# A change to a kernel

A Trainium2 kernel in Tile for eight cores. Each change is traced through the code before it is run; then its result is given, and at the end why.

## The inputs

From the reference program:

~~~python
kernel_name = 'mk_xattn_ffn_d1_seqx_r8_0d5e2b'
~~~

The reference program's inputs, by name, type and shape, before any split over the cores:

~~~text
x: bfloat16 [4, 256, 256]
ctx_512: bfloat16 [4, 256, 64]
L0_xattn_W_k: bfloat16 [64, 64]
L0_xattn_b_k: bfloat16 [64]
L0_xattn_ln_gamma: bfloat16 [256]
L0_xattn_ln_beta: bfloat16 [256]
L0_ffn_router_w: bfloat16 [32, 256]
L0_ffn_router_b: bfloat16 [32]
L0_ffn_gate_w: bfloat16 [32, 192, 256]
L0_ffn_up_w: bfloat16 [32, 192, 256]
L0_ffn_down_w: bfloat16 [32, 256, 192]
L0_ffn_shared_gate_w: bfloat16 [192, 256]
L0_ffn_shared_up_w: bfloat16 [192, 256]
L0_ffn_shared_down_w: bfloat16 [256, 192]
~~~

## The kernel

This version passes the check below.

~~~python
from concourse import mybir
import concourse.bass as bass
from concourse import replica_groups as rg
F32 = mybir.dt.float32
BF16 = mybir.dt.bfloat16
U32 = mybir.dt.uint32
ACT = mybir.ActivationFunctionType
ALU = mybir.AluOpType
AX = mybir.AxisListType
CAP = 40
N = 8 * CAP
def input_shard_spec():
    return {
        "x": (("core_a", "core_b"), "hbm", None),
        "ctx_512": (("core_a", "core_b"), None, None),
    }
def kernel(tc, ins, outs):
    nc = tc.nc
    with (
        tc.sbuf_pool(name="sb", bufs=1) as sb,
        tc.psum_pool(name="ps", bufs=1) as pp,
        tc.psum_pool(name="pa", bufs=1) as pa,
        tc.manual_schedule(),
    ):
        body(tc, nc, ins, outs, sb, pp, pa)
def body(tc, nc, ins, outs, sb, pp, pa):
    V, S, G, T = nc.vector, nc.scalar, nc.gpsimd, nc.tensor
    def bank(k, dtype=F32):
        return pp.tile([128, 512 if dtype == F32 else 1024], dtype, name=f"b{k}", tag=f"b{k}")
    def tile(name, shape, dtype=BF16):
        return sb.tile(shape, dtype, name=name)
    send = [tile(f"send{j}", [128, 8, 2, CAP]) for j in range(4)]
    recv = [tile(f"recv{j}", [128, 8, 2, CAP]) for j in range(4)]
    rs = [tile(f"rs{j}", [128, 2, 256]) for j in range(4)]
    qs = [tile(f"qs{j}", [128, 2, 256]) for j in range(4)]
    rt = [tile(f"rt{j}", [128, 256]) for j in range(2)]
    qt = [tile(f"qt{j}", [128, 256]) for j in range(2)]
    fin = tile("fin", [128, 256])
    every = tile("every", [128, 8, 256])
    x = tile("x", [128, 256])
    ctx = tile("ctx", [128, 2, 128])
    wk = tile("wk", [128, 128])
    rw = tile("rw", [32, 256])
    gam = tile("gam", [128, 256])
    bet = tile("bet", [128, 256])
    rb = tile("rb", [128, 32])
    n0 = tile("n0", [128, 4, 256])
    n1 = tile("n1", [128, 4, 256])
    n2 = tile("n2", [128, 4, 256])
    nd = tile("nd", [128, 2, 4, 192])
    ndt = tile("ndt", [128, 2, 4, 64])
    s0 = tile("s0", [128, 256])
    s1 = tile("s1", [128, 256])
    s2 = tile("s2", [128, 256])
    sd = tile("sd", [128, 2, 192])
    idle = tile("idle", [128, 384])
    act_t = [tile(f"at{j}", [128, 2 * N]) for j in range(2)]
    act_m = [tile(f"am{j}", [128, 384]) for j in range(2)]
    sat = tile("sat", [128, 128])
    rhl = tile("rhl", [128, 256])
    cen = tile("cen", [128, 2, 256])
    ident = tile("ident", [128, 128])
    upper = tile("upper", [128, 128])
    slot = tile("slot", [128, CAP, 8])
    ctxc = tile("ctxc", [128, 2, 128])
    ones = tile("ones", [128, 32])
    ncap = tile("ncap", [32, 1], F32)
    over = tile("over", [32, 32], F32)
    flag = tile("flag", [32, 1], F32)
    V.memset(idle[:].bitcast(U32), 0)
    V.memset(wk[:].bitcast(U32), 0)
    pid = nc.sync.partition_id()
    S.dma_start(out=ctx[:, :, 0:64], in_=ins["ctx_512"][0].rearrange("(c p) d -> p c d", p=128))
    S.dma_start(out=x[:], in_=ins["x"][0])
    S.dma_start(out=wk[0:64, 0:64], in_=ins["L0_xattn_W_k"][:, :])
    S.preload_act_table_set("natural_log_exp_and_others")
    es = bass.ds(pid * 4, 4)
    gw, uw, dw = ins["L0_ffn_gate_w"], ins["L0_ffn_up_w"], ins["L0_ffn_down_w"]
    nc.sync.dma_start(out=n0[:], in_=gw[es, 0:128, :].rearrange("e i h -> i e h"))
    nc.sync.dma_start(out=gam[:], in_=ins["L0_xattn_ln_gamma"][:].unsqueeze(0).to_broadcast([128, 256]))
    nc.sync.dma_start(out=rw[:], in_=ins["L0_ffn_router_w"][:, :])
    nc.sync.dma_start(out=n1[:], in_=uw[es, 0:128, :].rearrange("e i h -> i e h"))
    nc.sync.dma_start(out=n2[0:64], in_=gw[es, 128:192, :].rearrange("e i h -> i e h"))
    nc.sync.dma_start(out=n2[64:128], in_=uw[es, 128:192, :].rearrange("e i h -> i e h"))
    nc.sync.dma_start(out=bet[:], in_=ins["L0_xattn_ln_beta"][:].unsqueeze(0).to_broadcast([128, 256]))
    nc.sync.dma_start(out=rb[:], in_=ins["L0_ffn_router_b"][:].unsqueeze(0).to_broadcast([128, 32]))
    sgw, suw, sdw = ins["L0_ffn_shared_gate_w"], ins["L0_ffn_shared_up_w"], ins["L0_ffn_shared_down_w"]
    for c in range(2):
        nc.sync.dma_start(out=nd[:, c], in_=dw[es, c * 128 : (c + 1) * 128, :].rearrange("e p i -> p e i"))
    nc.sync.dma_start(out=s0[:], in_=sgw[0:128, :])
    nc.sync.dma_start(out=s1[:], in_=suw[0:128, :])
    nc.sync.dma_start(out=s2[0:64], in_=sgw[128:192, :])
    nc.sync.dma_start(out=s2[64:128], in_=suw[128:192, :])
    nc.sync.dma_start(out=sd[:], in_=sdw[:, :].rearrange("(c p) i -> p c i", p=128))
    V.memset(cen[:], -1.0 / 256)
    V.memset(ctx[:, :, 64:128], 0.0)
    V.memset(ident[:].bitcast(U32), 0)
    V.memset(upper[:], 1.0)
    V.memset(ctxc[:].bitcast(U32), 0)
    G.affine_select(
        out=cen[:], in_=cen[:], compare_op=ALU.not_equal, fill=255.0 / 256, base=0,
        pattern=[[128, 2], [-1, 256]], channel_multiplier=1,
    )
    G.affine_select(
        out=ident[:], in_=ident[:], compare_op=ALU.not_equal, fill=1.0, base=0,
        pattern=[[-1, 128]], channel_multiplier=1,
    )
    V.memset(rhl[64:128].bitcast(U32), 0)
    for j in range(2):
        V.memset(act_t[j][:].bitcast(U32), 0)
    V.memset(sat[:].bitcast(U32), 0)
    V.memset(ones[:], 1.0)
    V.memset(ncap[:], -float(CAP))
    V.memset(act_m[0][:, N:384], 0.0)
    V.memset(act_m[1][:, 0:64], 0.0)
    G.memset(every[:, 1:8, :].bitcast(U32), 0)
    coll = tc.collective(
        replica_groups=[list(range(8))],
        shared_outs=[t[:] for t in recv + qs + qt] + [every[:]],
        sems=13,
    )
    with coll as cc:
        sems = list(cc.sems)
        G.affine_select(
            out=upper[:], in_=upper[:], compare_op=ALU.is_gt, fill=0.0, base=0,
            pattern=[[1, 128]], channel_multiplier=-1,
        )
        G.iota(
            slot[:], pattern=[[1, CAP], [0, 8]], base=1, channel_multiplier=0, allow_small_or_imprecise_dtypes=True
        )
        wps = [pa.tile([128, 512], F32, name="acc", tag="acc")]
        def warm(n, cols=128):
            for _ in range(n):
                T.matmul(wps[0][:, 0:cols], lhsT=idle[:, 0:128], rhs=idle[:, 0:cols], start=True, stop=True,
                         skip_group_check=True)
        warm(5, 384)
        ps_t = bank(0)
        for c in range(2):
            T.matmul(ps_t[:, 0:256], lhsT=ctx[:, c, :], rhs=cen[:, c, :], start=c == 0, stop=c == 1)
        ps_c = bank(1)
        for o in range(2):
            for c in range(2):
                T.matmul(
                    ps_c[:, o * 64 : o * 64 + 64], lhsT=cen[:, c, o * 128 : (o + 1) * 128],
                    rhs=ctx[:, c, 0:64], start=c == 0, stop=c == 1,
                )
        ps_x = bank(2, BF16)
        for c in range(2):
            T.transpose(ps_x[:, c * 128 : (c + 1) * 128], x[:, c * 128 : (c + 1) * 128], ident[:])
        ps_g = bank(3)
        T.matmul(ps_g[:, 0:128], lhsT=wk[:], rhs=wk[:], start=True, stop=True)
        warm(2)
        st = tile("st", [128, 6], F32)
        mv = tile("mv", [128, 2], F32)
        eps = tile("eps", [128, 1], F32)
        v0 = tile("v0", [128, 1], F32)
        m2 = tile("m2", [128, 1], F32)
        xc = tile("xc", [128, 256], F32)
        rst = tile("rst", [32, 6], F32)
        rmv = tile("rmv", [32, 2], F32)
        rwc = tile("rwc", [32, 256], F32)
        ctxT = tile("ctxT", [128, 256])
        gm = tile("gm", [128, 128])
        xT = tile("xT", [128, 2, 128])
        V.bn_stats(out=st[:], in_=x[:])
        S.copy(out=ctxT[:], in_=ps_t[:, 0:256])
        V.tensor_copy(out=ctxc[:, :, 0:64], in_=ps_c[:, 0:128].rearrange("p (o d) -> p o d", o=2))
        V.tensor_copy(out=xT[:], in_=ps_x[:, 0:256].rearrange("p (c t) -> p c t", c=2))
        S.copy(out=gm[:], in_=ps_g[:, 0:128])
        ps_a = bank(4)
        for c in range(2):
            T.matmul(ps_a[:, 0:128], lhsT=ctxc[:, c, :], rhs=xT[:, c, :], start=c == 0, stop=c == 1)
        ps_h = [bank(5), bank(6)]
        for k in range(2):
            T.matmul(ps_h[k][:, 0:256], lhsT=gm[:], rhs=ctxT[:], start=True, stop=True)
        hT = [tile(f"hT{k}", [128, 256]) for k in range(2)]
        xa = tile("xa", [128, 128])
        V.tensor_copy(out=xa[:], in_=ps_a[:, 0:128])
        V.bn_aggr(out=mv[:], in_=st[:])
        S.copy(out=hT[0][:], in_=ps_h[0][:, 0:256])
        V.scalar_tensor_tensor(
            out=hT[1][:], in0=ps_h[1][:, 0:256], scalar=16.0, in1=gam[:], op0=ALU.mult, op1=ALU.mult
        )
        warm(2)
        ps_s = [bank(0), bank(1)]
        for k in range(2):
            T.matmul(ps_s[k][:, 0:256], lhsT=xa[:], rhs=hT[k][:], start=True, stop=True)
        V.bn_stats(out=rst[:], in_=rw[:])
        V.bn_aggr(out=rmv[:], in_=rst[:])
        V.tensor_scalar(out=rwc[:], in0=rw[:], scalar1=rmv[:, 0:1], scalar2=16.0, op0=ALU.subtract, op1=ALU.mult)
        V.tensor_copy(out=rhl[0:32], in_=rwc[:])
        G.tensor_scalar(out=eps[:], in0=mv[:, 1:2], scalar1=1e-5, scalar2=256.0 * 256.0 * 1e-6, op0=ALU.add, op1=ALU.mult)
        G.tensor_scalar(
            out=v0[:], in0=mv[:, 1:2], scalar1=256.0, scalar2=256.0 * 1e-5 + 1.0 / 256, op0=ALU.mult, op1=ALU.add
        )
        G.tensor_scalar(out=m2[:], in0=mv[:, 0:1], scalar1=1.0 / 256, scalar2=None, op0=ALU.add)
        sq = tile("sq", [128, 256])
        ss = tile("ss", [128, 2], F32)
        lv = tile("lv", [128, 2], F32)
        rstd = tile("rstd", [128, 2], F32)
        S.activation(out=sq[:], in_=ps_s[0][:, 0:256], func=ACT.Square, accum_out=ss[:, 0:1])
        S.activation(out=lv[:, 0:1], in_=ss[:, 0:1], func=ACT.Ln, bias=eps[:], scale=1.0)
        S.activation(out=rstd[:, 0:1], in_=lv[:, 0:1], func=ACT.Exp, scale=-0.5)
        G.tensor_scalar(out=xc[:], in0=x[:], scalar1=m2[:], scalar2=None, op0=ALU.subtract)
        G.tensor_tensor(out=rhl[32:64], in0=rwc[:], in1=rhl[0:32], op=ALU.subtract)
        guT = [[tile(f"guT{j}{c}", [128, 384]) for c in range(2)] for j in range(4)]
        sguT = [tile(f"sguT{c}", [128, 384]) for c in range(2)]
        def gate_up_t(ps, srcs):
            for m, src in enumerate(srcs):
                for c in range(2):
                    o = (c * 3 + m) * 128
                    T.transpose(ps[:, o : o + 128], src[:, c * 128 : (c + 1) * 128], ident[:])
        def gate_up_copy(copy, dst, ps, cs=(0, 1)):
            for c in cs:
                copy(out=dst[c][:], in_=ps[:, c * 384 : (c + 1) * 384])
        pgu = {}
        def expert_w(j, ps):
            pgu[j] = ps
            gate_up_t(pgu[j], [n[:, j, :] for n in (n0, n1, n2)])
        expert_w(0, bank(2, BF16))
        gate_up_copy(S.copy, guT[0], pgu[0])
        expert_w(1, bank(4, BF16))
        expert_w(2, bank(5, BF16))
        warm(2)
        ps_r = bank(3, BF16)
        for c in range(2):
            T.transpose(ps_r[:, c * 128 : (c + 1) * 128], rhl[:, c * 128 : (c + 1) * 128], ident[:])
        warm(2)
        lg = tile("lg", [128, 256], F32)
        V.scalar_tensor_tensor(
            out=lg[:], in0=ps_s[1][:, 0:256], scalar=rstd[:, 0:1], in1=bet[:], op0=ALU.mult, op1=ALU.add
        )
        nmax = tile("nmax", [128, 1], F32)
        V.tensor_reduce(out=nmax[:], in_=lg[:], axis=AX.X, op=ALU.max, negate=True)
        ex = tile("ex", [128, 256])
        es_ = tile("esum", [128, 1], F32)
        S.activation(out=ex[:], in_=lg[:], func=ACT.Exp, bias=nmax[:], scale=1.0, accum_out=es_[:])
        rT = tile("rT", [128, 2, 64])
        V.tensor_copy(
            out=rT[:], in_=ps_r[:, 0:256].rearrange("p (c k) -> p c k", c=2)[:, :, 0:64]
        )
        gate_up_copy(V.tensor_copy, guT[1], pgu[1], (0,))
        ps_l = bank(6)
        for c in range(2):
            for k in range(2):
                T.matmul(
                    ps_l[:, 0:32], lhsT=xT[:, c, :], rhs=rT[:, c, k * 32 : (k + 1) * 32],
                    start=c + k == 0, stop=c + k == 2,
                )
        lx = tile("lx", [128, 32], F32)
        rsum = tile("rsum", [128, 1], F32)
        ps_e = bank(0, BF16)
        for c in range(2):
            T.transpose(ps_e[:, c * 128 : (c + 1) * 128], ex[:, c * 128 : (c + 1) * 128], ident[:])
        dT = [tile("dT0", [128, 4, 256]), tile("dT1", [128, 2, 256])]
        sdT = tile("sdT", [128, 2, 256])
        def down_t(ps, k, j):
            for c in range(2):
                T.transpose(ps[:, k * 256 + c * 128 : k * 256 + c * 128 + 128], nd[:, c, j, 0:128], ident[:])
        warm(6)
        S.activation(out=sq[:], in_=ex[:], func=ACT.Square, accum_out=ss[:, 1:2])
        eT = tile("eT", [128, 2, 128])
        S.copy(out=eT[:], in_=ps_e[:, 0:256].rearrange("p (c t) -> p c t", c=2))
        sx = tile("sx", [128, 1], F32)
        t1 = tile("t1", [128, 1], F32)
        y = tile("y", [128, 256], F32)
        V.reciprocal(out=rsum[:], in_=es_[:])
        V.scalar_tensor_tensor(
            out=lg[:], in0=ex[:], scalar=2.0, in1=xc[:], op0=ALU.mult, op1=ALU.mult, accum_out=sx[:]
        )
        G.tensor_scalar(out=y[:], in0=ex[:], scalar1=rsum[:], scalar2=None, op0=ALU.mult)
        G.tensor_tensor(out=y[:], in0=y[:], in1=xc[:], op=ALU.add)
        V.scalar_tensor_tensor(out=t1[:], in0=ss[:, 1:2], scalar=rsum[:], in1=sx[:], op0=ALU.mult, op1=ALU.add)
        V.tensor_copy(out=lx[:], in_=ps_l[:, 0:32])
        gate_up_copy(V.tensor_copy, guT[1], pgu[1], (1,))
        S.activation(out=lv[:, 1:2], in_=t1[:], func=ACT.Ln, bias=v0[:], scale=rsum[:])
        S.activation(out=rstd[:, 1:2], in_=lv[:, 1:2], func=ACT.Exp, scale=-0.5)
        S.preload_act_table(ACT.Silu)
        ps_la = bank(1)
        for c in range(2):
            for k in range(2):
                T.matmul(
                    ps_la[:, 0:32], lhsT=eT[:, c, :], rhs=rT[:, c, k * 32 : (k + 1) * 32],
                    start=c + k == 0, stop=c + k == 2,
                )
        expert_w(3, pa.tile([128, 1024], BF16, name="acc", tag="acc"))
        psd = bank(2, BF16)
        for j in range(2):
            down_t(psd, j, j)
        psd1 = bank(3, BF16)
        for j in range(2):
            down_t(psd1, j, 2 + j)
        sgps = bank(4, BF16)
        gate_up_t(sgps, [s0, s1, s2])
        l1 = tile("l1", [128, 32], F32)
        lo = tile("lo", [128, 36], F32)
        m4 = tile("m4", [128, 8], F32)
        NEG = -1.0e30
        G.memset(lo[:, 32:36], NEG)
        G.memset(m4[:], NEG)
        V.scalar_tensor_tensor(out=l1[:], in0=ps_la[:, 0:32], scalar=rsum[:], in1=lx[:], op0=ALU.mult, op1=ALU.add)
        V.scalar_tensor_tensor(
            out=lo[:, 0:32], in0=l1[:], scalar=rstd[:, 1:2], in1=rb[:], op0=ALU.mult, op1=ALU.add
        )
        xn = tile("xn", [128, 256])
        G.tensor_scalar(out=xn[:], in0=y[:], scalar1=rstd[:, 1:2], scalar2=16.0, op0=ALU.mult, op1=ALU.mult)
        m8 = tile("m8", [128, 8], F32)
        V.max(out=m8[:], in_=lo[:, 0:32])
        left = tile("left", [128, 36], F32)
        top = tile("top", [128, 32], F32)
        nh = tile("nh", [128, 1], F32)
        th = tile("th", [128, 2, 32], F32)
        ws = tile("ws", [128, 1], F32)
        cw = tile("cw", [128, 4, 8])
        G.tensor_scalar(out=nh[:], in0=m8[:, 0:1], scalar1=-0.5, scalar2=None, op0=ALU.mult)
        G.tensor_copy(out=m4[:, 0:4], in_=m8[:, 0:4])
        G.tensor_copy(out=ndt[:], in_=nd[:, :, :, 128:192])
        mask = tile("mask", [128, 32])
        V.tensor_scalar(out=mask[:], in0=lo[:, 0:32], scalar1=m8[:, 3:4], scalar2=None, op0=ALU.is_ge)
        V.tensor_copy(out=dT[0][:, 0:2, :], in_=psd[:, 0:512].rearrange("p (j h) -> p j h", j=2))
        ps_p = bank(0)
        T.matmul(ps_p[:, 0:32], lhsT=upper[:], rhs=mask[:], start=True, stop=True)
        ps_o = bank(1)
        T.matmul(ps_o[0:32, 0:32], lhsT=ones[:], rhs=mask[:], start=True, stop=True)
        for m in range(2):
            for c in range(2):
                o = 512 + m * 256 + c * 128
                T.transpose(psd1[:, o : o + 128], sd[:, c, m * 64 : m * 64 + 128], ident[:])
        for c in range(2):
            T.transpose(sgps[:, 768 + c * 128 : 896 + c * 128], xn[:, c * 128 : (c + 1) * 128], ident[:])
        q = tile("q", [128, 4, 8])
        V.scalar_tensor_tensor(
            out=q[:].rearrange("p j d -> p d j"), in0=ps_p[:, 0:32].rearrange("p (d j) -> p d j", j=4), scalar=1.0,
            in1=mask[:].rearrange("p (d j) -> p d j", j=4), op0=ALU.add, op1=ALU.mult,
        )
        S.activation(out=over[:], in_=ps_o[0:32, 0:32], func=ACT.Relu, bias=ncap[:], scale=1.0, accum_out=flag[:])
        gate_up_copy(S.copy, guT[2], pgu[2])
        pm = tile("pm", [128, 4, CAP, 8])
        gps = {}
        def onehot(e, j):
            e.tensor_tensor(
                out=pm[:, j], in0=slot[:], in1=q[:, j, :].unsqueeze(1).to_broadcast([128, CAP, 8]), op=ALU.is_equal
            )
        def gather(j):
            gps[j] = [bank(k) for k in ((6, 1), (0, 5))[j % 2]]
            for c in range(2):
                T.matmul(
                    gps[j][c][:, 0:N], lhsT=xn[:, c * 128 : (c + 1) * 128],
                    rhs=pm[:, j].rearrange("p s d -> p (s d)"), start=True, stop=True,
                )
        def collect(j, second=V.tensor_copy):
            for c, copy in ((0, S.copy), (1, second)):
                copy(
                    out=send[j][:, :, c, :].rearrange("p d s -> p s d"),
                    in_=gps[j][c][:, 0:N].rearrange("p (s d) -> p s d", d=8),
                )
            inc = cc.remote_dma_broadcast_einops(
                recv[j][:].rearrange("p r c s -> p r (c s)"), send[j][:].rearrange("p r c s -> p r (c s)"),
                remote_sem=sems[j], rearrange="R p S f -> S p R f",
            )
            cc.wait_inc(sems[j], inc, acquire=[recv[j][:]])
        onehot(V, 0)
        gather(0)
        onehot(V, 1)
        gather(1)
        for j in range(2):
            for c in range(2):
                T.transpose(
                    psd[:, 512 + j * 256 + c * 128 : 640 + j * 256 + c * 128],
                    ndt[:, c, 2 * j : 2 * j + 2, :].rearrange("p j i -> p (j i)"), ident[:],
                )
        onehot(V, 2)
        V.match_replace(out=left[:], in_to_replace=m4[:], in_values=lo[:], imm_value=NEG)
        collect(0)
        gather(2)
        onehot(V, 3)
        collect(1)
        gather(3)
        collect(2)
        collect(3)
        S.activation(out=th[:, 0, :], in_=lo[:, 0:32], func=ACT.Tanh, bias=nh[:], scale=0.5)
        V.tensor_tensor(out=top[:], in0=left[:, 0:32], in1=lo[:, 0:32], op=ALU.not_equal)
        gate_up_copy(S.copy, guT[3], pgu[3], (0,))
        V.tensor_copy(out=dT[0][:, 2:4, :], in_=psd[:, 512:1024].rearrange("p (j h) -> p j h", j=2))
        G.tensor_scalar(out=th[:, 1, :], in0=th[:, 0, :], scalar1=-1.0, scalar2=1.0, op0=ALU.mult, op1=ALU.add)
        G.tensor_scalar(out=th[:, 0, :], in0=th[:, 0, :], scalar1=1.0, scalar2=None, op0=ALU.add)
        G.tensor_tensor(out=th[:, 0, :], in0=th[:, 0, :], in1=top[:], op=ALU.mult)
        V.reciprocal(out=th[:, 1, :], in_=th[:, 1, :])
        pw = tile("pw", [128, 4, 32, 8])
        pwt = tile("pwt", [128, 4, 8, 8])
        def weigh(j):
            b = 8 * (j % 2)
            G.tensor_tensor(
                out=pw[:, j], in0=pm[:, j, b : b + 32], in1=cw[:, j, :].unsqueeze(1).to_broadcast([128, 32, 8]),
                op=ALU.mult,
            )
            b = 32 - 32 * (j % 2)
            G.tensor_tensor(
                out=pwt[:, j], in0=pm[:, j, b : b + 8], in1=cw[:, j, :].unsqueeze(1).to_broadcast([128, 8, 8]),
                op=ALU.mult,
            )
        up = {}
        def expert_up(j):
            up[j] = {}
            for m, k in zip((2, 0, 1), ((6, 1, 0), (5, 2, 1), (0, 5, 2), (6, 5, 0))[j]):
                up[j][m] = bank(k)
                for c in range(2):
                    T.matmul(
                        up[j][m][:, 0:N], lhsT=guT[j][c][:, m * 128 : (m + 1) * 128], rhs=recv[j][:, :, c, :],
                        start=c == 0, stop=c == 1,
                    )
        def expert_act(j):
            g = sb.tile([128, N], BF16, name="g", bufs=2)
            gt = sb.tile([128, N], BF16, name="gt", bufs=2)
            S.activation(out=gt[64:128], in_=up[j][2][0:64, 0:N], func=ACT.Silu)
            S.activation(out=g[:], in_=up[j][0][:, 0:N], func=ACT.Silu)
            b = 64 * (j % 2)
            def mult(out, gate, up_):
                V.tensor_tensor(
                    out=out.rearrange("p (s o) -> p s o", o=8), in0=gate.rearrange("p (o s) -> p s o", o=8),
                    in1=up_.rearrange("p (o s) -> p s o", o=8), op=ALU.mult,
                )
            if j == 1:
                V.scalar_tensor_tensor(
                    out=top[:], in0=th[:, 0, :], scalar=1.0, in1=th[:, 1, :], op0=ALU.mult, op1=ALU.mult,
                    accum_out=ws[:],
                )
            mult(act_t[j // 2][b : b + 64, j % 2 * N : j % 2 * N + N], gt[64:128], up[j][2][64:128, 0:N])
            if j == 1:
                V.reciprocal(out=ws[:], in_=ws[:])
            mult(act_m[j % 2][:, b : b + N], g[:], up[j][1][:, 0:N])
        pos, pts = {}, {}
        def expert_down(j):
            if j < 3:
                po = bank((6, 1, 2)[j])
                po = [po[:, 0:256], po[:, 256:512]]
            else:
                po = [bank(k)[:, 0:256] for k in (3, 4)]
            odd = j % 2
            if not odd:
                pts[j // 2] = acc[:, 256:512]
            pt = pts[j // 2]
            main, tail = dT[j // 2][:, odd, :], dT[0][:, 2 + j // 2, :]
            def shared_block():
                c = 256 - 256 * odd
                T.matmul(pt, lhsT=act_m[odd][:, c : c + 128], rhs=main, start=not odd, stop=False, skip_group_check=True)
                if odd:
                    T.matmul(pt, lhsT=act_t[j // 2][:, 256:384], rhs=tail, start=False, stop=True, skip_group_check=True)
            if odd:
                shared_block()
            for k, o in enumerate(po):
                c = (k + odd) * 128
                T.matmul(o, lhsT=act_m[odd][:, c : c + 128], rhs=main, start=True, stop=False)
                c += 256 * odd
                T.matmul(o, lhsT=act_t[j // 2][:, c : c + 128], rhs=tail, start=False, stop=True)
            if not odd:
                shared_block()
            pos[j] = po
        def expert_return(j):
            po, pt = pos[j], pts[j // 2]
            if j % 2:
                k = j // 2
                S.copy(out=rt[k][:], in_=pt)
                inc = cc.remote_dma_broadcast_einops(
                    qt[k][:], rt[k][:], remote_sem=sems[8 + k], rearrange="R (a S) f -> S (a R) f"
                )
                cc.wait_inc(sems[8 + k], inc, acquire=[qt[k][:]])
            S.copy(out=rs[j][:, 0, :], in_=po[0])
            V.tensor_copy(out=rs[j][:, 1, :], in_=po[1])
            inc = cc.remote_dma_broadcast_einops(
                qs[j][:], rs[j][:], remote_sem=sems[4 + j], rearrange="R (a S) b f -> S (a R) b f"
            )
            cc.wait_inc(sems[4 + j], inc, acquire=[qs[j][:]])
        expert_up(0)
        pT = [tile(f"pT{j}", [128, 2, 2, 128]) for j in range(2)]
        pTt = tile("pTt", [128, 2, 128])
        def one_hot_t(ps, j):
            for k in range(2):
                for b in range(2):
                    o = (k * 2 + b) * 128
                    T.transpose(
                        ps[:, o : o + 128],
                        pw[:, 2 * j + k].rearrange("p s d -> p (s d)")[:, b * 128 : (b + 1) * 128], ident[:],
                    )
            T.transpose(ps[:, 512:640], pwt[:, 2 * j : 2 * j + 2].rearrange("p j s d -> p (j s d)"), ident[:])
        def one_hot_copy(copy, ps, j):
            copy(out=pT[j][:], in_=ps[:, 0:512].rearrange("p (j b t) -> p j b t", j=2, b=2))
            copy(out=pTt[:, j, :], in_=ps[:, 512:640])
        expert_act(0)
        gate_up_copy(S.copy, guT[3], pgu[3], (1,))
        acc = pa.tile([128, 512], F32, name="acc", tag="acc")
        expert_up(1)
        expert_act(1)
        G.tensor_scalar(
            out=cw[:].rearrange("p j d -> p d j"), in0=top[:].rearrange("p (d j) -> p d j", j=4),
            scalar1=ws[:], scalar2=1.8, op0=ALU.mult, op1=ALU.mult,
        )
        weigh(0)
        weigh(1)
        xnT = tile("xnT", [128, 2, 128])
        S.copy(out=dT[1][:], in_=psd1[:, 0:512].rearrange("p (j h) -> p j h", j=2))
        gate_up_copy(S.copy, sguT, sgps, (0,))
        V.tensor_copy(out=sdT[:], in_=psd1[:, 512:1024].rearrange("p (m h) -> p m h", m=2))
        expert_down(0)
        expert_up(2)
        expert_return(0)
        weigh(2)
        weigh(3)
        expert_act(2)
        expert_down(1)
        expert_up(3)
        expert_return(1)
        expert_act(3)
        gate_up_copy(S.copy, sguT, sgps, (1,))
        S.copy(out=xnT[:], in_=sgps[:, 768:1024].rearrange("p (c t) -> p c t", c=2))
        expert_down(2)
        pso0 = bank(1, BF16)
        one_hot_t(pso0, 0)
        expert_return(2)
        one_hot_copy(V.tensor_copy, pso0, 0)
        expert_down(3)
        sg = tile("sg", [128, 2, 128])
        sa = tile("sa", [128, 128])
        def own_up(ps):
            for m in range(3):
                for c in range(2):
                    T.matmul(
                        ps[:, m * 128 : (m + 1) * 128], lhsT=sguT[c][:, m * 128 : (m + 1) * 128], rhs=xnT[:, c, :],
                        start=c == 0, stop=c == 1,
                    )
        def own_act(ps):
            S.activation(out=sg[:, 0, :], in_=ps[:, 0:128], func=ACT.Silu)
            S.activation(out=sg[64:128, 1, :], in_=ps[0:64, 256:384], func=ACT.Silu)
            V.tensor_tensor(out=sa[:], in0=sg[:, 0, :], in1=ps[:, 128:256], op=ALU.mult)
            V.tensor_tensor(out=sat[64:128], in0=sg[64:128, 1, :], in1=ps[64:128, 256:384], op=ALU.mult)
        pss = bank(5)
        own_up(pss)
        pso1 = bank(6, BF16)
        one_hot_t(pso1, 1)
        expert_return(3)
        V.tensor_copy(out=pT[1][:, 0], in_=pso1[:, 0:256].rearrange("p (b t) -> p b t", b=2))
        own_act(pss)
        S.copy(out=pT[1][:, 1], in_=pso1[:, 256:512].rearrange("p (b t) -> p b t", b=2))
        S.copy(out=pTt[:, 1, :], in_=pso1[:, 512:640])
        E = mybir.EngineType
        flagged = nc.values_load(
            flag[0:1, 0:1].bitcast(mybir.dt.int32), engines=[E.PE, E.Activation, E.DVE, E.SP, E.Pool],
            skip_runtime_bounds_check_because="only compared with 0",
        )
        def add(lhsT, rhs, start=False, stop=False):
            T.matmul(acc[:, 0:256], lhsT=lhsT, rhs=rhs, start=start, stop=stop, skip_group_check=True)
        def combine(j, last=False):
            for b in range(2):
                add(pT[j // 2][:, j % 2, b, :], qs[j][:, b, :], start=j + b == 0, stop=last and b == 1)
        def beyond():
            E = mybir.EngineType
            I32 = mybir.dt.int32
            ow = tile("ow", [128, 32], F32)
            V.scalar_tensor_tensor(
                out=ow[:].rearrange("p (d j) -> p d j", j=4), in0=q[:].rearrange("p j d -> p d j"), scalar=float(CAP),
                in1=top[:].rearrange("p (d j) -> p d j", j=4), op0=ALU.is_gt, op1=ALU.mult,
            )
            V.tensor_scalar(out=ow[:], in0=ow[:], scalar1=ws[:], scalar2=1.8, op0=ALU.mult, op1=ALU.mult)
            ids = tile("ids", [32, 32], F32)
            lst = tile("lst", [32, 32], F32)
            num = tile("num", [32, 1], F32)
            lsti = tile("lsti", [32, 32], I32)
            numi = tile("numi", [32, 1], I32)
            V.tensor_scalar(out=over[:], in0=over[:], scalar1=0.0, scalar2=None, op0=ALU.is_gt)
            V.tensor_reduce(out=num[:], in_=over[:], axis=AX.X, op=ALU.add)
            G.iota(ids[:], pattern=[[1, 32]], base=1, channel_multiplier=0, allow_small_or_imprecise_dtypes=True)
            V.tensor_tensor(out=ids[:], in0=ids[:], in1=over[:], op=ALU.mult)
            for k in range(4):
                V.max(out=lst[:, k * 8 : k * 8 + 8], in_=ids[:])
                if k < 3:
                    V.match_replace(
                        out=ids[:], in_to_replace=lst[:, k * 8 : k * 8 + 8], in_values=ids[:], imm_value=0.0
                    )
            V.tensor_scalar(out=lst[:], in0=lst[:], scalar1=-1.0, scalar2=0.0, op0=ALU.add, op1=ALU.max)
            V.tensor_copy(out=lsti[:], in_=lst[:])
            V.tensor_copy(out=numi[:], in_=num[:])
            n = nc.values_load(numi[0:1, 0:1], min_val=0, max_val=32)
            with tc.For_i(0, n) as i:
                e = nc.values_load(lsti[0:1, bass.ds(i, 1)], engines=[E.SP, E.DVE], min_val=0, max_val=31)
                one = bass.ds(e, 1)
                def row(w, a, b):
                    return w[one, a:b, :].rearrange("e i h -> i (e h)")
                nc.sync.dma_start(out=s0[:], in_=row(gw, 0, 128))
                nc.sync.dma_start(out=s1[:], in_=row(uw, 0, 128))
                nc.sync.dma_start(out=s2[0:64], in_=row(gw, 128, 192))
                nc.sync.dma_start(out=s2[64:128], in_=row(uw, 128, 192))
                for c in range(2):
                    nc.sync.dma_start(out=sd[:, c], in_=row(dw, c * 128, c * 128 + 128))
                pg = bank(0, BF16)
                gate_up_t(pg, [s0, s1, s2])
                gate_up_copy(S.copy, sguT, pg)
                pd = bank(1, BF16)
                for m in range(2):
                    for c in range(2):
                        o = m * 256 + c * 128
                        T.transpose(pd[:, o : o + 128], sd[:, c, m * 64 : m * 64 + 128], ident[:])
                S.copy(out=sdT[:], in_=pd[:, 0:512].rearrange("p (m h) -> p m h", m=2))
                pu = bank(2)
                own_up(pu)
                own_act(pu)
                po = bank(3)
                T.matmul(po[:, 0:256], lhsT=sa[:], rhs=sdT[:, 0, :], start=True, stop=False)
                T.matmul(po[:, 0:256], lhsT=sat[:], rhs=sdT[:, 1, :], start=False, stop=True)
                V.scalar_tensor_tensor(
                    out=y[:], in0=po[:, 0:256], scalar=ow[:, one], in1=y[:], op0=ALU.mult, op1=ALU.add
                )
        combine(0)
        combine(1)
        add(pTt[:, 0, :], qt[0][:])
        combine(2)
        add(sa[:], sdT[:, 0, :])
        add(sat[:], sdT[:, 1, :])
        add(pTt[:, 1, :], qt[1][:])
        combine(3, True)
        with tc.If(flagged != 0):
            beyond()
        V.scalar_tensor_tensor(out=fin[:], in0=acc[:, 0:256], scalar=m2[:], in1=y[:], op0=ALU.add, op1=ALU.add)
        out = outs[0].rearrange("b s h -> (b s) h").rearrange("(r p) f -> p r f", p=128)
        nc.sync.dma_start(out=out[:, 0, :], in_=fin[:])
        pieces = [slice(0, 32), slice(32, 80), slice(80, 128)]
        for arm in tc.SwitchCoreId([mybir.EngineType.Pool], n=128):
            rank = arm.logical % 8
            phys = [rg.logical_to_physical_core_id(arm.logical - rank + r, arm.node_id_4) for r in range(8)]
            masks = [rg.get_dma_mask_from_physical(phys[r], phys[0]) for r in range(8)]
            to = rg.PhysicalAddress.from_phys(phys[0])
            for k, rows in enumerate(pieces):
                if rank:
                    cc.remote_dma(
                        every[rows, rank, :], fin[rows, :], remote_sem=sems[10 + k], pid=to.pnc, routing_id=to.rid,
                        dma_engine_mask=masks[rank],
                    )
                else:
                    cc.wait_inc(sems[10 + k], sum(m.bit_count() for m in masks[1:]), acquire=[every[rows, 1:8, :]])
        for k, rows in enumerate(pieces):
            (nc.scalar if k % 2 else nc.sync).dma_start(out=out[rows, 1:8, :], in_=every[rows, 1:8, :])
~~~

## The check

Each version is built for the chip and then run in the instruction-level simulator with its race detector on. The run must end, and the outputs must be finite and agree with the reference within bounds. A version can fail by a data race, a semaphore race, a deadlock, NaN or inf, wrong values, a read of memory that it has not written, or a refusal by the build. The simulator fills memory that was never written with NaN and refuses most reads of bytes that still belong to an earlier tile. Tile gives a tile its slot at its first write; tiles of one tag take their slots in the order in which the code first writes them, while other ready work may be reordered; a deadlock over slots is found when the kernel is built.

## Change 1, to the kernel above

~~~diff
--- before.py
+++ after.py
@@ -199,8 +199,7 @@
         lv = tile("lv", [128, 2], F32)
         rstd = tile("rstd", [128, 2], F32)
         S.activation(out=sq[:], in_=ps_s[0][:, 0:256], func=ACT.Square, accum_out=ss[:, 0:1])
-        S.activation(out=lv[:, 0:1], in_=ss[:, 0:1], func=ACT.Ln, bias=eps[:], scale=1.0)
-        S.activation(out=rstd[:, 0:1], in_=lv[:, 0:1], func=ACT.Exp, scale=-0.5)
+        G.tensor_scalar(out=rstd[:, 0:1], in0=ss[:, 0:1], scalar1=eps[:], scalar2=-0.5, op0=ALU.add, op1=ALU.pow)
         G.tensor_scalar(out=xc[:], in0=x[:], scalar1=m2[:], scalar2=None, op0=ALU.subtract)
         G.tensor_tensor(out=rhl[32:64], in0=rwc[:], in1=rhl[0:32], op=ALU.subtract)
         guT = [[tile(f"guT{j}{c}", [128, 384]) for c in range(2)] for j in range(4)]
~~~

### Trace

1. The diff has one hunk. It removes two ScalarE activations: `lv[:, 0:1]` = Ln(ss + eps), and `rstd[:, 0:1]` = Exp(-0.5·lv). It adds one GpSimd `tensor_scalar` that writes `rstd[:, 0:1]` from `ss[:, 0:1]`, with `scalar1=eps[:]` (op add) and `scalar2=-0.5` (op pow). Buffers touched: `ss`, `eps`, `rstd` and `lv`, all F32 in SBUF. No PSUM bank, tag, slot, shape or explicit semaphore changes.

2. Arithmetic. The old form gives exp(-0.5·ln(ss+eps)) = (ss+eps)^-0.5. The new form, `op0=ALU.add` then `op1=ALU.pow` with -0.5, gives (ss+eps)^-0.5. Operand order: is the result (in+eps)^(-0.5) or (-0.5)^(in+eps)? The neighbouring `op0=ALU.subtract` with `in0=rw[:]`, `scalar1=rmv[:, 0:1]` must be rw − mean, so the tensor is the left operand and the scalar the right. The base is ss+eps. The values agree.

3. Sign of the base. `ss[:, 0:1]` is a sum of squares, so it is ≥ 0. `eps` is (var + 1e-5)·65536·1e-6, with var ≥ 0, so it is at least about 6.5e-7. The base is strictly positive and pow gives no NaN. In fp32 the result is at most about 1240, hence finite.

4. Writers before the read. `eps` is written by `G.tensor_scalar(out=eps[:], in0=mv[:, 1:2], ...)`, above the new line on the same engine. `ss[:, 0:1]` is written by the accum_out of `S.activation(out=sq[:], in_=ps_s[0][:, 0:256], ...)` directly above. Both names are written, and under those names. No unwritten read arises.

5. Order. `eps` is written and read on GpSimd. The Trainium skill's GPSIMD reference warns that consecutive Pool instructions do not hold the Q7 cores together, though each core serves its own 16 partitions. Both instructions cover partitions 0..127 with the same mapping, so each core reads what it wrote itself; Tile also tracks the RAW through its access history. The Scalar-to-Pool edge on `ss` is a cross-engine RAW that Tile gives a semaphore. `manual_schedule` concerns the order; the code has no hand-written waits for ordinary tiles, such as the V read of `rstd`, so waits are still generated. No race follows.

6. Readers of `rstd[:, 0:1]`. `V.scalar_tensor_tensor(out=lg[:], in0=ps_s[1][:, 0:256], scalar=rstd[:, 0:1], ...)` now waits on Pool instead of ScalarE. The later `S.activation(out=rstd[:, 1:2], ...)` writes a different column. Is there a reader of `lv[:, 0:1]` left? The remaining uses are `lv[:, 1:2]` in the second Ln and Exp, so column 0 is simply never written and never read. This closes.

7. Deadlock. Pool now waits on ScalarE's Square, which needs `ps_s[0]` from TensorE: `xa`, `hT[0]`. Do those need a later Pool instruction? `xa` comes from `ps_a` through V, `hT[0]` from S, and `ctxc`, `xT` and `ident` from earlier work. The Pool lines behind it, `xc` and `rhl[32:64]`, feed `ps_r` transposes and the `lg` product, both issued after `ps_s` matmuls. On TensorE, `expert_w(0..2)` and the `warm` calls precede `ps_r`, and none needs Pool output beyond `ident`. On ScalarE, the next item after Square is `gate_up_copy(S.copy, guT[0], pgu[0])`, which needs only TensorE. No cycle.

8. Legality of the operands. All are in SBUF, so the PSUM ban on GpSimd is not touched. `scalar1` is a `[128,1]` F32 pointer, and `scalar2` an immediate; pointer with immediate on Pool already appears in `G.tensor_scalar(out=xn[:], in0=y[:], scalar1=rstd[:, 1:2], scalar2=16.0, ...)`. Is `ALU.pow` allowed on Pool? The Trainium skill does not say. It describes GpSimd as running software kernels for elementwise work, and no printed line forbids the op; this remains the open point, not closed by any line.

9. Activation tables. `S.preload_act_table_set("natural_log_exp_and_others")` stays, and the softmax Exp and second Ln/Exp still use that set, before `S.preload_act_table(ACT.Silu)`. Square ran there already. Removing two activations leaves the loads consistent.

10. Precision. The old form passed with table Ln and Exp errors; a direct pow is not expected to be worse. Routing through top-4 depends on small logit differences, but a closer `rstd` should move towards the reference.

11. Weighing. No fault follows from the values, writers, order or slots. The riskiest new access is Pool's read of `ss[:, 0:1]`, closed by the Tile RAW edge from the Square's `accum_out=ss[:, 0:1]`. The residual risk is a build refusal of pow on Pool. The forecast is a pass, with H the alternative.

Verdict before the run: it passes the check (chance of passing: 77 in 100).

### Result

The version was refused by the build.

~~~text
AssertionError: tensor_scalar on nc.gpsimd: op0=add and op1=pow must each be one of bypass, add, subtract, mult, max, min, is_equal, is_gt, is_ge, is_le, is_lt, the Pool engine's TENSOR_SCALAR op set (neuron-cc: NCC_IXCG966 "Instruction engine check failed (Pool)"; a bit-vector op pair is a Vector-engine-only form there, NCC_IBIR766). not_equal and the bit-vector ops run on nc.vector.tensor_scalar; divide, pow, mod and abs_max on neither engine's tensor_scalar
~~~

## Trying a fix

Step 8 left open whether Pool takes `pow`. The message closes it: `op0=add` is in the listed set, `op1=pow` is not, on neither engine's `tensor_scalar`. The repair keeps `rstd[:, 0:1]` off ScalarE: a bit-pattern seed on Vector, then three Newton steps on Pool using only add and mult.

~~~diff
--- before.py
+++ after.py
@@ -200,5 +200,16 @@
         rstd = tile("rstd", [128, 2], F32)
         S.activation(out=sq[:], in_=ps_s[0][:, 0:256], func=ACT.Square, accum_out=ss[:, 0:1])
-        G.tensor_scalar(out=rstd[:, 0:1], in0=ss[:, 0:1], scalar1=eps[:], scalar2=-0.5, op0=ALU.add, op1=ALU.pow)
+        nw = tile("nw", [128, 1], F32)
+        G.tensor_scalar(out=lv[:, 0:1], in0=ss[:, 0:1], scalar1=eps[:], scalar2=None, op0=ALU.add)
+        V.tensor_scalar(
+            out=rstd[:, 0:1].bitcast(mybir.dt.int32), in0=lv[:, 0:1].bitcast(mybir.dt.int32),
+            scalar1=-0.5, scalar2=1597463007.0, op0=ALU.mult, op1=ALU.add,
+        )
+        for _ in range(3):
+            G.tensor_scalar(
+                out=nw[:], in0=rstd[:, 0:1], scalar1=rstd[:, 0:1], scalar2=lv[:, 0:1], op0=ALU.mult, op1=ALU.mult
+            )
+            G.tensor_scalar(out=nw[:], in0=nw[:], scalar1=-0.5, scalar2=1.5, op0=ALU.mult, op1=ALU.add)
+            G.tensor_tensor(out=rstd[:, 0:1], in0=rstd[:, 0:1], in1=nw[:], op=ALU.mult)
         G.tensor_scalar(out=xc[:], in0=x[:], scalar1=m2[:], scalar2=None, op0=ALU.subtract)
         G.tensor_tensor(out=rhl[32:64], in0=rwc[:], in1=rhl[0:32], op=ALU.subtract)
~~~

Every Pool op is now in the permitted set. The base is positive, so the seed is within about 3.5 percent, and three steps bring it to fp32 rounding. Vector waits only for Pool's add and Pool then for the seed, with no cycle. `nw` adds one fp32 column. The main risk is the build or the simulator treating the int32 view in `tensor_scalar` otherwise than through fp32. Chance of passing: 84 in 100.

The patched version passed the check.

The pass confirms that the build takes the patched operators and that the outputs stay within bounds; the patched version was not run on a chip. The patch cures the fault for the check and keeps `rstd[:, 0:1]` off ScalarE. It gives up the single instruction: one Vector and ten Pool instructions replace it. That three Newton steps are needed was not tested, nor was the 3.5 percent of the seed measured.

## Why change 1 failed

The deciding rule comes from the message: on `nc.gpsimd` each operator of a `tensor_scalar` is judged by itself, and one outside Pool's set is refused as the instruction is built, before anything is simulated. Moving the same line to `nc.vector` would not have helped. Before the change, `ACT.Ln` and `ACT.Exp` with `scale=-0.5` formed the power on ScalarE without any pow operator.

On a chip. The build refuses this version, so no program exists and nothing reaches a chip.

The trace in hindsight. Step 8 asked the right question and left it open with "no printed line forbids the op". The `xn` line that it cites shows that the operand form is accepted, but it uses `ALU.mult` twice and says nothing about pow. Step 11 named Pool's read of `ss[:, 0:1]` as the riskiest new access, while the refusal concerned the operator alone; it kept the refusal only as a residual risk.

The kernel gave a hint: its Pool `tensor_scalar` calls use only add, subtract and mult, and both inverse square roots go through Ln and Exp on ScalarE, although that takes two instructions. A hint is not the rule, but someone who knows Pool's operator set could settle the line on sight.

The algebra of step 2 and the positive base of step 3 hold, and the patched version rests on both: its seed and its Newton steps need a positive base. Step 10's remark on the precision of a direct pow was never run.

To carry over. When a change moves a calculation to a `tensor_scalar` on GpSimd, check `op0` and `op1` one by one against Pool's op set; pow is refused on that engine's `tensor_scalar` and, by the message, on VectorE's too.
